# Graph network with attention layers and relational message passing over sorted edges

A Trainium2 kernel in raw Bass, and a series of changes to it. Each change is traced through the code, then its result is given.

The kernel runs two attention layers and then three relational layers over 512 tiles of 128 edge slots, taken as 256 pairs in 32 trips of eight. In relational layer 0 the tensor engine computes a pair's edge weights into `bank[slot % 2]`, the scalar engine copies them into `ewst`, and SP stores `ewst` to `ew_d` for the later layers. The vector engine multiplies the weights with gathered rows into `prod`, the scalar engine applies a Relu into `msg`, the tensor engine sums `msg` against the one-hot `oh`, and the vector engine adds the sums into `racc`. Semaphores that count pairs order these engines, and a slot of a two-slot buffer is rewritten only after waits that cover its last use. After each relational layer the vector engine builds the output rows in `orow`, which lies on the same bytes of `rows` as `ewst`.

## The inputs

The reference program's inputs, by name, type and shape:

~~~text
x: float32 [3125, 256]
src: int32 [53125]
dst: int32 [53125]
edge_attr_32: float32 [53125, 32]
edge_type_3: int32 [53125]
L0_gnn_w1q: float32 [256, 256]
L0_gnn_b1q: float32 [256]
L0_gnn_w1k: float32 [256, 256]
L0_gnn_b1k: float32 [256]
L0_gnn_w1v: float32 [256, 256]
L0_gnn_b1v: float32 [256]
L0_gnn_w1s: float32 [256, 256]
L0_gnn_b1s: float32 [256]
L0_gnn_g1: float32 [256]
L0_gnn_be1: float32 [256]
L0_gnn_w2q: float32 [256, 256]
L0_gnn_b2q: float32 [256]
L0_gnn_w2k: float32 [256, 256]
L0_gnn_b2k: float32 [256]
L0_gnn_w2v: float32 [256, 256]
L0_gnn_b2v: float32 [256]
L0_gnn_w2s: float32 [256, 256]
L0_gnn_b2s: float32 [256]
L0_gnn_g2: float32 [256]
L0_gnn_be2: float32 [256]
L1_gnn_W: float32 [3, 3, 256, 256]
L1_gnn_root: float32 [3, 256, 256]
L1_gnn_bias: float32 [3, 256]
L1_gnn_nn_w: float32 [256, 32]
L1_gnn_nn_b: float32 [256]
~~~

## The kernel

This version passes the check below. Parts that the changes do not touch are left out, as marked.

~~~python
from contextlib import ExitStack
import concourse.bass as bass
from concourse import mybir
ALU = mybir.AluOpType
ACT = mybir.ActivationFunctionType
AX = mybir.AxisListType
F32 = mybir.dt.float32
BF16 = mybir.dt.bfloat16
I32 = mybir.dt.int32
P = 128
N, D = 3125, 256
E = 53125
HEADS, HD = 4, 64
VW = HD + 1
ND = 32
NREL = 3
W = 32
NW = -(-N // W)
NT = -(-N // P)
WPT = P // W
NWP = NT * WPT
NP = NT * P
NTAIL = N - (NT - 1) * P
T = (E + NW * (P - 1)) // P
U = 8
TU = 2 * U
Q = 4
QUADS = TU // Q
RL = 4
TRIPS = T // TU
PAIRS = T // 2
EP, EJ = 128, 416
EW = E // EP
ELAST = E - EP * EW
CG = 4
G = EJ // CG
GU = 4
GTRIPS = G // GU
REC = 36
C_SRC, C_DL, C_SEG = ND, ND + 1, ND + 2
SEG = NREL * W
KVW = D + HEADS * VW
UC = 64
PADS = 16
ER = 4
NUC = T // UC
EO = 8
NB = -(-NP // 512)
DG = 5
HG, OG = 5, 4
EPS = 1e-5
SCALE = HD ** -0.5
MASKED, RESTART, KEEP = 1e30, 1e29, -1e30
assert 0 < NT < TRIPS and UC % PADS == 0 and P * PADS <= N and NT % HG == 0 and NT % DG == 0 and (NT - 1) % OG == 0
assert EW == EJ - 1 and 0 < ELAST < EP and G % GU == 0 and T == TRIPS * TU and G == GTRIPS * GU and NWP > NW and T % P == 0
class Count:
    def __init__(self, sem):
        self.sem, self.n = sem, 0
    def inc(self, instruction, by=1):
        instruction.then_inc(self.sem, by)
        self.n += by
        return self.n
def live(trip, u, lag):
    return not isinstance(trip, int) or 0 <= trip * U + u - lag < PAIRS
def run_steps(eng, lag, step):
    for u in range(U):
        step(0, u)
    with eng.Fori(1, TRIPS) as trip:
        for u in range(U):
            step(trip, u)
    for u in range(lag):
        step(TRIPS, u)
def run_node_steps(eng, lag, step):
    for u in range(U):
        step(0, u, True)
    with eng.Fori(1, NT) as trip:
        for u in range(U):
            step(trip, u, True)
    with eng.Fori(NT, TRIPS) as trip:
        for u in range(U):
            step(trip, u, False)
    for u in range(lag):
        step(TRIPS, u, False)
def tile_of(trip, u, lag):
    return trip * U + (u - lag), (u - lag) % U, trip if u >= lag else trip - 1
def quads_before(trip, u):
    return trip * (QUADS // 2) + u // 4
def wait_freed(eng, sem, value):
    if not isinstance(value, int) or value > 0:
        eng.wait_ge(sem, value)
def build(nc, a, out):
    ctx = ExitStack()
    with ctx:
        def sb(name, shape, dt):
            return ctx.enter_context(nc.sbuf_tensor(name, shape, dt))
        def sem(name):
            return ctx.enter_context(nc.semaphore(name))
        def dram(name, shape, dt=F32):
            return nc.dram_tensor(name, shape, dt, kind="Internal").ap()
# ... lines 100 to 102 left out
        kv_d = [dram(f"kv_rows{l}", (NP, KVW)) for l in range(2)]
        ew_d = dram("edge_weights", (PAIRS, P, 2 * D))
        h_d = [dram(f"h_rows{l}", (NP, D)) for l in range(3)]
        ident = sb("ident", [P, P], F32)
# ... lines 107 to 132 left out
        REGION = 2 * NP + NWP * P + NWP * VW
# ... lines 134 to 142 left out
        racc = region[:, 0:2 * NREL * NP].rearrange("p (s n) -> p s n", n=NP)
        assert 2 * NREL * NP <= at and 2 * UC * REC <= NWP * VW and NT * D <= NWP * VW
        gring = sb("gring", [P, TU // 2, KVW], F32)
        gring_ht = ht_flat[:, 0:TU // 2 * KVW].rearrange("p (u k) -> p u k", k=KVW)
        gring_r = gring[:, :, :].rearrange("p u k -> p (u k)")[:, 0:TU * D].rearrange("p (u f) -> p u f", f=D)
        def kv_slot(i):
            return gring[:, i, :] if i < TU // 2 else gring_ht[:, i - TU // 2, :]
        xr = sb("xr", [P, 3, D], F32)
        rows = sb("rows", [P, 2 * KVW], F32)
        kvrow = rows[:, :].rearrange("p (s k) -> p s k", s=2)
        orow = rows[:, 0:4 * D].rearrange("p (s f) -> p s f", s=4)
        ewst = rows[:, 0:4 * D].rearrange("p (s f) -> p s f", s=2)
        hrow, hts = xr[:, 0, :], xr[:, 1, :].rearrange("p (c n) -> p c n", c=2)
        base = ht_flat[:, :].rearrange("p (i f) -> p i f", f=D)
# ... lines 157 to 159 left out
        def sort_space(n, dt=F32):
            space = region[0:EP, sort_at[0]:sort_at[0] + n]
            sort_at[0] += n
            return space if dt == F32 else space.bitcast(dt)
        dst_e, typ_e, src_e, int_e = (sort_space(EJ, I32) for _ in range(4))
        row_e = sort_space(EJ, I32)
# ... lines 166 to 199 left out
        def ring_space(n):
            space = rings[:, ring_at[0]:ring_at[0] + n]
            ring_at[0] += n
            return space
# ... lines 204 to 213 left out
        oh = ring_space(2 * Q * SEG).rearrange("p (h t s) -> p h t s", h=2, t=Q)
        prod = ring_space(2 * 2 * D).rearrange("p (s f) -> p s f", s=2)
        msg = ring_space(2 * 2 * D).rearrange("p (s f) -> p s f", s=2)
        def ew_slot(i):
            return eat_flat[:, i, :] if i < 2 else ewst[:, i - 2, :]
        cnt_t = ring_space(NWP)[0:SEG, :]
        inv_t = ring_space(NREL * NT).rearrange("p (r i) -> p r i", i=NT)
        ln_at = [0]
        def ln_space(k):
            space = prod[:, :, :].rearrange("p s f -> p (s f)")[:, ln_at[0]:ln_at[0] + NT * k]
            ln_at[0] += NT * k
            return space.rearrange("p (i k) -> p i k", k=k)
# ... lines 226 to 232 left out
        bank = [ctx.enter_context(nc.psum_tensor(f"bank{i}", [P, 512], F32)) for i in range(8)]
# ... lines 234 to 271 left out
        s_eat = [sem(f"s_eat{i}") for i in range(2)]
        s_oh, s_ew, s_prod, s_msg, s_sp, s_racc, s_rc = (sem(n) for n in ("s_oh", "s_ew", "s_prod", "s_msg", "s_sp", "s_racc", "s_rc"))
        s_clr = sem("s_clr")
        s_dn = sem("s_dn")
        s_dv = sem("s_dv")
        s_htp = sem("s_htp")
        s_ht = sem("s_ht")
        s_hrow = sem("s_hrow")
        s_root = sem("s_root")
        s_base = sem("s_base")
        s_ewc = sem("s_ewc")
        s_ewo = [sem(f"s_ewo{i}") for i in range(2)]
        s_ewl = [sem(f"s_ewl{i}") for i in range(ER)]
        s_ho = [[sem(f"s_ho{l}_{i}") for i in range(4)] for l in range(2)]
        s_ln = sem("s_ln")
        s_out = sem("s_out")
        pool_n, vec_n = Count(s_pool), Count(s_vec)
        events = {}
        def event(name):
            if name not in events:
                events[name] = sem("e_" + name)
            return events[name]
        ROWSTEPS = 8
        NPROJ = [NT + 2 * 2 * NB + NT, 2 * 2 * NB + NT]
        LAG_S, LAG_WT, LAG_O, LAG_ACC = 1, 2, 3, 4
        LAG_RELU, LAG_SUM, LAG_RACC = 1, 1, 2
        ADDS = 2
        STEPD = NREL
        U_ROWS, U_ROOT, U_BASE = 2, 4, 6
        def gpsimd_program(g):
            def step(ins):
                return pool_n.inc(ins)
            step(g.memset(ident[:, :], 0.0))
            step(g.memset(before[:, :], 1.0))
            step(g.memset(ones_b[:, :], 1.0))
            step(g.memset(ones_f[:, :], 1.0))
            step(g.memset(ones_w[:, :], 1.0))
            step(g.memset(zeros_b[:, :], 0.0))
            step(g.memset(src_i[:, T:T + TU], 0))
            g.memset(dst_e[:, EW:EJ], NW * W).then_inc(event("no_edge"), 1)
            g.memset(typ_e[:, EW:EJ], 0).then_inc(event("no_edge"), 1)
            g.memset(src_e[:, EW:EJ], 0).then_inc(event("no_edge"), 1)
            step(g.memset(nnwt[:, :], 0.0))
            step(g.iota(iota_w[:, :, :], pattern=[[1, NW], [0, CG]], base=0, channel_multiplier=0,
                        allow_small_or_imprecise_dtypes=True))
            step(g.iota(iota_seg[:, :], pattern=[[1, SEG]], base=0, channel_multiplier=0,
                        allow_small_or_imprecise_dtypes=True))
# ... lines 319 to 338 left out
            def scatter(trip, slot, cut=False):
                g.wait_ge(s_sea[slot], 16 * (trip + (2 if cut else 1)))
                g.wait_ge(s_stage, 2 * (trip * GU + slot) + 2)
                g.sem_inc(s_gate)
                for c in range(CG):
                    n = ELAST if cut and c == CG - 1 else EP
                    g.indirect_dma_start(
                        out=rec_d, out_offset=bass.IndirectOffsetOnAxis(ap=stage_row[0:n, slot, c:c + 1], axis=0),
                        in_=stage[0:n, slot, c, :], in_offset=None).then_inc(s_scat[slot], 16)
# ... lines 348 to 354 left out
            def gather_layer(seq, rows, slot_rows, used, used_base):
                indices = seq * (1 + TRIPS * QUADS)
                def step(trip, u):
                    quad = u // 2
                    if u % 2 == 0:
                        g.wait_ge(s_idx, indices + 1 if isinstance(trip, int) else indices + 1 + (trip - 1) * QUADS + quad + 1)
                    if not isinstance(trip, int):
                        g.wait_ge(used, used_base + trip * U + u - U + 1)
                    elif seq == 1 and u == U // 2:
                        g.wait_ge(s_proj, sum(NPROJ))
                    g.sem_inc(s_gate)
                    for k in range(2):
                        i = 2 * u + k
                        g.indirect_dma_start(
                            out=slot_rows(i), out_offset=None, in_=rows,
                            in_offset=bass.IndirectOffsetOnAxis(ap=gidx[:, quad, i % Q:i % Q + 1], axis=0)).then_inc(s_g[u], 16)
                run_steps(g, 0, step)
            def divide(l):
                g.wait_ge(event("rden"), l + 1)
                for i in range(0, NWP, DG * WPT):
                    w = slice(i, i + DG * WPT)
                    g.tensor_tensor(acc[:, w, 0:HD], acc[:, w, 0:HD],
                                    rden[:, w].unsqueeze(2).to_broadcast([P, DG * WPT, HD]), ALU.mult).then_inc(event("divided"), 1)
            for l in range(2):
# ... lines 379 to 387 left out
                if l:
                    g.wait_ge(s_o, l * PAIRS)
                g.sem_inc(s_gate)
                gather_layer(l, kv_d[l], kv_slot, s_o, l * PAIRS)
                divide(l)
            g.wait_ge(event("normed"), 2 * NB)
# ... lines 394 to 399 left out
            for l in range(3):
                if l == 0:
                    g.wait_ge(s_h, 16 * (NT // HG))
                else:
                    for i in range(4):
                        g.wait_ge(s_ho[l - 1][i], 16 * len(range(i, NT, 4)))
                g.wait_ge(s_o, 2 * PAIRS)
                if l:
                    g.wait_ge(s_prod, l * PAIRS)
                g.sem_inc(s_gate)
                gather_layer(2 + l, h_d[l], lambda i: gring_r[:, i, :], s_prod, l * PAIRS)
                if l < 2:
                    for i in range(NT):
                        g.wait_ge(s_dn, l * NT + i + 1)
                        g.memset(racc[:, :, i * P:(i + 1) * P], 0.0).then_inc(s_clr, 1)
        def windows(engine, pair, table, unit):
            w = nc.values_load_multi_w_load_instructions(
                table[0:1, bass.ds(2 * pair, Q)], engines=(engine,), min_val=0, max_val=NW * unit,
                skip_runtime_bounds_check_because="the table counts the windows that end before a tile, of which there are NW")[1]
            return {0: w[0:2], 1: w[2:4]}
        def next_indices(copy, slot, r):
            copy(gidx[:, slot // 2, :], src_i[:, bass.ds((r + 1) * TU + slot // 2 * Q, Q)]).then_inc(s_idx, 1)
        def sync_program(sp):
# ... lines 423 to 431 left out
            def weights(slot, k, w, done):
                sp.dma_start(wts[:, slot, k, :, :], w.rearrange("(c p) n -> p c n", p=P)).then_inc(done, 16)
# ... lines 434 to 445 left out
            def load_rows(i, sem_used, used):
                tail = i == NT - 1
                slot = 2 if tail else i % 2
                if used is not None:
                    sp.wait_ge(sem_used, used)
                n = NTAIL if tail else P
                sp.dma_start(xr[0:n, slot, :], a["x"][i * P:i * P + n, :]).then_inc(s_xr[slot], 16)
            sp.wait_ge(event("cleared"), 1)
            for i in range(NT):
                load_rows(i, s_proj, i - 1 if 2 <= i < NT - 1 else None)
            for l in range(2):
                kv_base = NT if l == 0 else NPROJ[0]
                for i in range(NT):
                    sp.wait_ge(s_pev, kv_base + i + 1)
# ... lines 460 to 472 left out
                def step(trip, u):
                    t = trip * TU + 2 * u
                    if u % 2 == 0:
                        b = u // 2 % 2
                        wait_freed(sp, s_mask, (l * TRIPS + trip) * QUADS + u // 2 - 1)
                        sp.dma_start(dlb[:, b, :], dlt_d[bass.ds(t, Q), :].rearrange("t p -> (t p)")
                                     .partition_broadcast(P)).then_inc(s_dlb[b], 16)
                run_steps(sp, 0, step)
            sp.wait_ge(s_o, 2 * PAIRS)
            for i in range(NT):
                if i >= TU:
                    sp.wait_ge(s_add, ADDS * 2 * NT + i - TU + 1)
                n = NTAIL if i == NT - 1 else P
                sp.dma_start(gring_r[0:n, i % TU, :], a["x"][i * P:i * P + n, :]).then_inc(s_x2[i % TU], 16)
            for l in range(2):
# ... lines 488 to 491 left out
            for l in range(3):
                def attributes(trip, u):
                    quad = u // 2
                    wait_freed(sp, s_ew, trip * U + u - 2)
                    sp.dma_start(eat[0:ND, quad % 2, :, :],
                                 eat_d[bass.ds(trip, 1), :, quad * P:(quad + 1) * P]
                                 .rearrange("o (q j) e -> (o j) q e", q=Q)).then_inc(s_eat[quad % 2], 16)
                def store_weights(trip, u):
                    p, slot, r = tile_of(trip, u, 1)
                    sp.wait_ge(s_ewc, p + 1)
                    sp.dma_start(ew_d[bass.ds(p, 1), :, :].rearrange("o p f -> (o p) f"), ewst[:, slot % 2, :])\
                        .then_inc(s_ewo[slot % 2], 16)
                def load_weights(trip, u):
                    p = trip * U + u
                    wait_freed(sp, s_prod, l * PAIRS + p - ER + 1)
                    sp.dma_start(ew_slot(u % ER), ew_d[bass.ds(p, 1), :, :].rearrange("o p f -> (o p) f"))\
                        .then_inc(s_ewl[u % ER], 16)
                def step(trip, u, nodes):
                    if l == 0:
                        if u % 2 == 0 and live(trip, u, 0):
                            attributes(trip, u)
                        if live(trip, u, 1):
                            store_weights(trip, u)
                    else:
                        load_weights(trip, u)
                    if nodes and u == 0:
                        wait_freed(sp, s_htp, l * NT + trip)
                        sp.dma_start(hrow, h_d[l][bass.ds(trip * P, P), :]).then_inc(s_hrow, 16)
# ... lines 520 to 524 left out
                else:
                    for i in range(4):
                        sp.wait_ge(s_ho[l - 1][i], 16 * len(range(i, NT, 4)))
                    for i in range(2):
                        sp.wait_ge(s_ewo[i], 16 * PAIRS // 2)
                    sp.wait_ge(s_ew, PAIRS)
                run_node_steps(sp, 1 if l == 0 else 0, step)
                if l < 2:
                    for i in range(NT):
# ... lines 534 to 543 left out
        def load_relational(sp, l):
            if l == 0:
                sp.wait_ge(s_proj, sum(NPROJ))
            if l == 2:
                sp.wait_ge(s_dn, NT)
            for r in range(NREL):
                sp.dma_start(wts[:, l % 2, r, :, :], a["L1_gnn_W"][l, r, :, :].rearrange("(c p) n -> p c n", p=P))\
                    .then_inc(s_wr[l], 16)
            sp.dma_start(wts[:, l % 2, NREL, :, :], a["L1_gnn_root"][l, :, :].rearrange("(c p) n -> p c n", p=P))\
                .then_inc(s_wr[l], 16)
        def tensor_program(pe):
# ... lines 555 to 557 left out
            def count(trip, slot):
                pe.wait_ge(s_ohw, trip * GU + slot + 1)
                pe.matmul(cnt.rearrange("p (c w) -> p c w", c=CG), ones_b[0:EP, :], onehot_w[:, slot, :, :],
                          start=False, stop=False).then_inc(s_cntw, 1)
# ... lines 562 to 599 left out
            for l in range(2):
                project(pe, l)
                if l == 0:
# ... lines 603 to 618 left out
                    pe.wait_ge(event("dlt"), 1)
                else:
                    pe.wait_ge(s_pev, sum(NPROJ))
                attention_tiles(pe, l)
# ... lines 623 to 637 left out
            for l in range(3):
                if l == 0:
                    pe.wait_ge(event("nnwt"), 1)
                    pe.wait_ge(s_clr, 3)
                else:
                    pe.wait_ge(s_dv, STEPD * l * NT)
                pe.wait_ge(s_wr[l], 16 * (NREL + 1))
# ... lines 645 to 664 left out
        def project(pe, l):
            job = sum(NPROJ[:l])
            def free(job):
                if job >= 4:
                    pe.wait_ge(s_pev, job - 3)
                return bank[job % 4]
            if l == 0:
                for i in range(NT):
                    slot = 2 if i == NT - 1 else i % 2
                    pe.wait_ge(s_xr[slot], 16 * (1 if slot == 2 else i // 2 + 1))
                    b = free(job)
                    for c in range(2):
# ... lines 677 to 699 left out
        def attention_tiles(pe, l):
            at = l * PAIRS
            def step(trip, u):
                if live(trip, u, LAG_S):
                    p, slot, r = tile_of(trip, u, LAG_S)
                    pe.wait_ge(s_qa, at + p + 1)
                    pe.wait_ge(s_qd, at + p + 1)
                    pe.wait_ge(s_kt, at + p + 1)
                    wait_freed(pe, s_top, 2 * (at + p - 1))
                    for k in range(2):
                        for c in range(2):
                            ins = pe.matmul(bank[2 + slot % 2][c * 2 * W:(c + 1) * 2 * W, k * P:(k + 1) * P],
                                            qs[:, 2 * (slot % RL) + k, c, :], kt[:, slot % 2, k, c * P:(c + 1) * P],
                                            start=True, stop=True)
                    ins.then_inc(s_sc, 1)
                if live(trip, u, 0):
                    p, slot, r = tile_of(trip, u, 0)
                    pe.wait_ge(s_g[slot], 32 * (l * TRIPS + r + 1))
                    wait_freed(pe, s_kt, at + p - 1)
                    for k in range(2):
                        for c in range(2):
                            ins = pe.transpose(bank[slot % 2][:, (2 * k + c) * P:(2 * k + c + 1) * P],
                                               kv_slot(2 * slot + k)[:, c * P:(c + 1) * P], ident[:, :])
                    ins.then_inc(s_ktp, 1)
                if live(trip, u, LAG_WT):
                    p, slot, r = tile_of(trip, u, LAG_WT)
                    pe.wait_ge(s_e, at + p + 1)
                    wait_freed(pe, s_es, at + p - 1)
                    for k in range(2):
                        ins = pe.transpose(bank[4 + slot % 2][:, k * P:(k + 1) * P], et[:, 2 * (slot % RL) + k, 0:P], ident[:, :])
                    ins.then_inc(s_ep, 1)
                if live(trip, u, LAG_O):
                    p, slot, r = tile_of(trip, u, LAG_O)
                    pe.wait_ge(s_es, at + p + 1)
                    wait_freed(pe, s_acc, 2 * (at + p - 1))
                    for k in range(2):
                        for h in range(HEADS):
                            ins = pe.matmul(bank[6 + slot % 2][h * W:(h + 1) * W, k * VW:(k + 1) * VW],
                                            es[:, slot % 2, k, h * W:(h + 1) * W],
                                            kv_slot(2 * slot + k)[:, D + h * VW:D + (h + 1) * VW], start=True, stop=True)
                    ins.then_inc(s_o, 1)
            run_steps(pe, LAG_O, step)
        def relation_tiles(pe, l):
            at = l * PAIRS
            def step(trip, u, nodes):
                if l == 0 and live(trip, u, 0):
                    p, slot, r = tile_of(trip, u, 0)
                    b = slot // 2 % 2
                    if slot % 2 == 0:
                        pe.wait_ge(s_eat[b], 16 * (quads_before(r, slot) + 1))
                    wait_freed(pe, s_ewc, p - 1)
                    for k in range(2):
                        ins = pe.matmul(bank[slot % 2][:, k * D:(k + 1) * D], eat[:, b, 2 * (slot % 2) + k, :], nnwt[:, :],
                                        start=True, stop=True)
                    ins.then_inc(s_ew, 1)
                if nodes and u == U_ROWS:
                    pe.wait_ge(s_hrow, 16 * (l * NT + trip + 1))
                    wait_freed(pe, s_ht, l * NT + trip)
                    for c in range(2):
                        ins = pe.transpose(bank[2][:, c * P:(c + 1) * P], hrow[:, c * P:(c + 1) * P], ident[:, :])
                    ins.then_inc(s_htp, 1)
                if nodes and u == U_ROOT:
                    pe.wait_ge(s_ht, l * NT + trip + 1)
                    wait_freed(pe, s_base, l * NT + trip)
                    for c in range(2):
                        ins = pe.matmul(bank[3][:, 0:D], hts[:, c, :], wts[:, l % 2, NREL, c, :], start=c == 0, stop=c == 1)
                    ins.then_inc(s_root, 1)
                if live(trip, u, LAG_SUM):
                    p, slot, r = tile_of(trip, u, LAG_SUM)
                    if slot % 2 == 0:
                        pe.wait_ge(s_oh, QUADS * (l * TRIPS + r) + slot // 2 + 1)
                    pe.wait_ge(s_msg, at + p + 1)
                    wait_freed(pe, s_racc, 2 * (at + p - RL + 1))
                    b = bank[RL + slot % RL]
                    for k in range(2):
                        one = oh[:, slot // 2 % 2, 2 * (slot % 2) + k, :]
                        if l == 0:
                            pe.matmul(b[0:SEG, 4 * SEG + k:4 * SEG + k + 1], one, ones_f[:, :], start=True, stop=True)
                        for c in range(2):
                            ins = pe.matmul(b[:, (2 * k + c) * SEG:(2 * k + c + 1) * SEG],
                                            msg[:, slot % 2, (2 * k + c) * P:(2 * k + c + 1) * P], one, start=True, stop=True)
                    ins.then_inc(s_sp, 1)
            run_node_steps(pe, LAG_SUM, step)
        def scalar_program(act):
            ea_v = a["edge_attr_32"][0:EP * EW, :].rearrange("(p j) c -> p j c", p=EP)
            def staging(trip, slot, cut=False):
# ... lines 786 to 788 left out
                if cut:
                    act.dma_start(stage[:, slot, 0:CG - 1, 0:ND], ea_v[:, g * CG:EW, :]).then_inc(s_sea[slot], 16)
                    act.dma_start(stage[0:ELAST, slot, CG - 1, 0:ND], a["edge_attr_32"][EP * EW:E, :]).then_inc(s_sea[slot], 16)
                else:
                    act.dma_start(stage[:, slot, :, 0:ND], ea_v[:, bass.ds(g * CG, CG), :]).then_inc(s_sea[slot], 16)
                act.wait_ge(s_row, ROWSTEPS * (g + 1))
# ... lines 795 to 805 left out
                if b >= EO:
                    act.wait_ge(s_eato[b % EO], 16 * (b // EO))
                act.copy(eat_out[:, b % EO, :], bank[b % 4][:, :]).then_inc(s_eatc, 1)
                act.wait_ge(s_eatc, b + 1)
                act.dma_start(eat_d[b, :, :], eat_out[:, b % EO, :]).then_inc(s_eato[b % EO], 16)
            for l in range(2):
                attention_acts(act, l)
                act.wait_ge(event("var"), l + 1)
                act.activation(bn_t[:, :, 1], bn_t[:, :, 0], ACT.Sqrt).then_inc(event("std"), 1)
                act.wait_ge(event("affine"), l + 1)
                act.wait_ge(s_proj, sum(NPROJ[:l + 1]))
                for nb in range(NB):
                    block = slice(nb * 512, min(NP, (nb + 1) * 512))
                    for c in range(2):
                        ins = act.activation(ht[:, c, block], st[:, c, block], ACT.Identity, bias=bn_t[:, c, 3:4],
                                             scale=bn_t[:, c, 2:3])
                    ins.then_inc(event("normed"), 1)
            act.wait_ge(event("ln_var"), 1)
            act.activation(ln_sd[:, :, 1], ln_sd[:, :, 0], ACT.Sqrt).then_inc(event("ln_std"), 1)
            for l in range(3):
                def relation_step(trip, u, nodes):
                    if l == 0 and live(trip, u, 0):
                        p, slot, r = tile_of(trip, u, 0)
                        act.wait_ge(s_ew, p + 1)
                        if not isinstance(trip, int) or slot >= 2:
                            act.wait_ge(s_ewo[slot % 2], 16 * (r * (U // 2) + slot // 2))
                        act.copy(ewst[:, slot % 2, :], bank[slot % 2][:, :]).then_inc(s_ewc, 1)
                    if live(trip, u, LAG_RELU):
                        p, slot, r = tile_of(trip, u, LAG_RELU)
                        act.wait_ge(s_prod, l * PAIRS + p + 1)
                        wait_freed(act, s_sp, l * PAIRS + p - 1)
                        act.activation(msg[:, slot % 2, :], prod[:, slot % 2, :], ACT.Relu).then_inc(s_msg, 1)
                    if nodes and u == U_ROWS:
                        n = l * NT + trip
                        act.wait_ge(s_htp, n + 1)
                        wait_freed(act, s_root, n)
                        act.copy(hts[:, :, :], bank[2][:, 0:2 * P].rearrange("p (c n) -> p c n", c=2)).then_inc(s_ht, 1)
                run_node_steps(act, LAG_RELU, relation_step)
            act.wait_ge(event("ln_var"), 2)
            act.activation(ln_sd[:, :, 1], ln_sd[:, :, 0], ACT.Sqrt).then_inc(event("ln_std"), 1)
        def queries(slot, k, w):
            return qs[:, 2 * (slot % RL) + k, :, :], qblk[:, bass.ds(w, 1), :, :].rearrange("p o c m -> p (o c) m")
        def attention_acts(act, l):
            at = l * PAIRS
            pair_w = {}
            act.wait_ge(event("tables"), l + 1)
            act.wait_ge(s_pev, sum(NPROJ[:l + 1]))
            def step(trip, u):
                if live(trip, u, 0):
                    p, slot, r = tile_of(trip, u, 0)
                    if slot % 2 == 0:
                        pair_w.update(windows(mybir.EngineType.Activation, p, win_i, 1))
                    wait_freed(act, s_sc, at + p - RL + 1)
                    act.copy(*queries(slot, 0, pair_w[slot % 2][0])).then_inc(s_qa, 1)
                    act.wait_ge(s_ktp, at + p + 1)
                    if slot % 2:
                        next_indices(act.copy, slot, r)
                    wait_freed(act, s_sc, at + p - 1)
                    act.copy(kt[:, slot % 2, :, :].rearrange("p k m -> p (k m)"), bank[slot % 2][:, :]).then_inc(s_kt, 1)
                if live(trip, u, LAG_S):
                    p, slot, r = tile_of(trip, u, LAG_S)
                    wait_freed(act, s_acc, 2 * (at + p - RL + 1))
                    for k in range(2):
                        act.wait_ge(s_top, 2 * (at + p) + k + 1)
                        ins = act.activation(et[:, 2 * (slot % RL) + k, :], xs[:, 2 * (slot % 2) + k, :], ACT.Exp,
                                             bias=ntop[:, 2 * slot + k:2 * slot + k + 1], scale=-1.0)
                    ins.then_inc(s_e, 1)
                if live(trip, u, LAG_WT):
                    p, slot, r = tile_of(trip, u, LAG_WT)
                    act.wait_ge(s_ep, at + p + 1)
                    wait_freed(act, s_o, at + p - 1)
                    act.copy(es[:, slot % 2, :, :].rearrange("p k m -> p (k m)"), bank[4 + slot % 2][:, 0:2 * P]).then_inc(s_es, 1)
            run_steps(act, LAG_WT, step)
        def vector_program(v):
            def step(ins):
                return vec_n.inc(ins)
            def after():
                v.wait_ge(s_vec, vec_n.n)
            def tell(name, ins):
                ins.then_inc(event(name), 1)
                told[name] = told.get(name, 0) + 1
                v.wait_ge(event(name), told[name])
# ... lines 888 to 902 left out
            def one_hot(trip, slot):
                g = trip * GU + slot
                v.tensor_tensor(onehot_packed[:, slot, :, :],
                                win_f[:, bass.ds(g * CG, CG)].unsqueeze(1).to_broadcast([EP, NW, CG]),
                                iota_w[:, :, :], ALU.is_equal).then_inc(s_ohw, 1)
            def count_step(trip, slot):
                if not isinstance(trip, int):
                    v.wait_ge(s_cntw, trip * GU + slot - GU + 1)
                one_hot(trip, slot)
# ... lines 912 to 980 left out
            for l in range(2):
                projected(v, tell, l)
                if l == 0:
# ... lines 984 to 999 left out
                    after()
                else:
                    v.wait_ge(event("acc_cleared"), 1)
                attended(v, l)
# ... lines 1004 to 1036 left out
            def ln_stats(i):
                stats_of[i] = step(v.bn_stats(ln_st[:, i, :], x1[:, i, :]))
            def ln_aggregate(i):
                v.wait_ge(s_vec, stats_of[i])
                step(v.bn_aggr(ln_mv[:, i, :], ln_st[:, i, :]))
# ... lines 1042 to 1044 left out
                v.tensor_tensor(x1[:, i, :], bank[i % 2][:, 0:D], gring_r[:, i % TU, :], ALU.add).then_inc(s_add, 1)
                if i:
                    v.wait_ge(s_add, ADDS * 2 * NT + i)
                    ln_stats(i - 1)
                if i > 1:
                    ln_aggregate(i - 2)
            v.wait_ge(s_add, ADDS * 2 * NT + NT)
            ln_stats(NT - 1)
            for i in (NT - 2, NT - 1):
                ln_aggregate(i)
            layer_norm(v, step, after, tell, 0)
            v.wait_ge(s_clr, 3)
            for l in range(3):
                related(v, l)
                if l == 0:
                    v.wait_ge(event("cnt"), 1)
                    step(v.tensor_scalar(inv_t[:, :, :].rearrange("p r i -> p (r i)"), bank[7][:, 0:NREL * NT], 1.0, None, ALU.max))
                    after()
                    step(v.reciprocal(inv_t[:, :, :], inv_t[:, :, :]))
                    after()
                v.wait_ge(s_base, (l + 1) * NT)
                if l == 0:
                    for i in range(2):
                        v.wait_ge(s_ewo[i], 16 * PAIRS // 2)
                for i in range(NT):
                    n = l * NT + i
                    b = 2 * (n % 2)
                    v.wait_ge(s_dn, n + 1)
                    if l < 2 and i >= 4:
                        v.wait_ge(s_ho[l][i % 4], 16 * (i // 4))
                    o = orow[:, i % 4, :]
                    for r in range(NREL):
                        p = bank[b + r // 2][:, r % 2 * D:(r % 2 + 1) * D]
                        if r:
                            v.wait_ge(s_dv, STEPD * n + r)
                        v.scalar_tensor_tensor(o, p, inv_t[:, r, i:i + 1], o if r else base[:, i, :], ALU.mult, ALU.add)\
                            .then_inc(s_dv, 1)
                    if l == 2:
                        if i:
                            v.wait_ge(s_vec, residual)
                            ln_stats(i - 1)
                        if i > 1:
                            ln_aggregate(i - 2)
                        v.wait_ge(s_dv, STEPD * (n + 1))
                        residual = step(v.tensor_tensor(x1[:, i, :], x1[:, i, :], o, ALU.add))
# ... lines 1090 to 1094 left out
        def layer_norm(v, step, after, tell, n):
            after()
            tell("ln_var", v.tensor_scalar(ln_sd[:, :, 0], ln_mv[:, :, 1], EPS, None, ALU.add))
            v.wait_ge(event("ln_std"), n + 1)
            step(v.reciprocal(ln_sd[:, :, 1], ln_sd[:, :, 1]))
            after()
            for i in range(NT):
                v.tensor_scalar(x1[:, i, :], x1[:, i, :], ln_mv[:, i, 0:1], ln_sd[:, i, 1:2], ALU.subtract, ALU.mult)\
                    .then_inc(s_ln, 1)
# ... lines 1104 to 1147 left out
        def first_indices(v):
            v.tensor_copy(gidx[:, :, :].rearrange("p q i -> p (q i)"), src_i[:, 0:TU]).then_inc(s_idx, 1)
        def attended(v, l):
            at = l * PAIRS
            pair_w, query_w = {}, {}
            v.wait_ge(s_pev, sum(NPROJ[:l + 1]))
            def old_top(p, slot, k):
                i = 2 * slot + k
                wait_freed(v, s_top, 2 * (at + p) + k)
                v.tensor_tensor(xs[:, 2 * (slot % 2) + k, P:P + 1], ntop[:, (i - 1) % TU:(i - 1) % TU + 1],
                                restart_t[:, i:i + 1], ALU.max).then_inc(s_old, 1)
# ... lines 1159 to 1170 left out
            def add_sums(p, slot, k):
                if k == 0:
                    v.wait_ge(s_o, at + p + 1)
                wait_freed(v, s_acc, 2 * (at + p) + k)
                o = acc_flat[:, bass.ds(pair_w[slot % 2][k], VW)]
                v.scalar_tensor_tensor(o, o, et[:, 2 * (slot % RL) + k, P:P + 1],
                                       bank[6 + slot % 2][:, k * VW:(k + 1) * VW], ALU.mult, ALU.add).then_inc(s_acc, 1)
            def step(trip, u):
                scored, summed = live(trip, u, LAG_S), live(trip, u, LAG_ACC)
                ps, slot_s, rs = tile_of(trip, u, LAG_S)
                pa, slot_a, ra = tile_of(trip, u, LAG_ACC)
                if live(trip, u, 0):
                    p, slot, r = tile_of(trip, u, 0)
                    if slot % 2 == 0:
                        query_w.update(windows(mybir.EngineType.DVE, p, win_i, 1))
                    wait_freed(v, s_sc, at + p - RL + 1)
                    v.tensor_copy(*queries(slot, 1, query_w[slot % 2][1])).then_inc(s_qd, 1)
                if summed and slot_a % 2 == 0:
                    pair_w.update(windows(mybir.EngineType.DVE, pa, win_v, VW))
                if scored:
                    if slot_s == 0:
                        v.tensor_copy(restart_t[:, :], restart[:, bass.ds(rs * TU, TU)]).then_inc(s_rst, 1)
                        v.wait_ge(s_rst, l * TRIPS + rs + 1)
                    wait_freed(v, s_e, at + ps - 1)
                    old_top(ps, slot_s, 0)
                if summed:
                    add_sums(pa, slot_a, 0)
                if scored:
                    new_top(ps, slot_s, rs, 0)
                if summed:
                    add_sums(pa, slot_a, 1)
                if scored:
                    old_top(ps, slot_s, 1)
                if u % 2 == 0 and live(trip, u, 0):
                    b = u // 2 % 2
                    v.wait_ge(s_dlb[b], 16 * (quads_before(l * TRIPS + trip, u) + 1))
                    v.tensor_scalar(mask[:, b, :, :].rearrange("p t e -> p (t e)"), dlb[:, b, :], part_dl[:, 0:1], MASKED,
                                    ALU.not_equal, ALU.mult).then_inc(s_mask, 1)
                if scored:
                    new_top(ps, slot_s, rs, 1)
            run_steps(v, LAG_ACC, step)
        def related(v, l):
            at = l * PAIRS
            pair_w = {}
            def step(trip, u, nodes):
                if u % 2 == 0 and live(trip, u, 0):
                    b = u // 2 % 2
                    wait_freed(v, s_sp, at + trip * U + u - 2)
                    v.tensor_tensor(oh[:, b, :, :],
                                    seg_f[:, bass.ds(trip * TU + 2 * u, Q)].unsqueeze(2).to_broadcast([P, Q, SEG]),
                                    iota_seg[:, :].unsqueeze(1).to_broadcast([P, Q, SEG]), ALU.is_equal).then_inc(s_oh, 1)
                if live(trip, u, 0):
                    p, slot, r = tile_of(trip, u, 0)
                    v.wait_ge(s_g[slot], 32 * ((2 + l) * TRIPS + r + 1))
                    if l == 0:
                        v.wait_ge(s_ewc, p + 1)
                    else:
                        v.wait_ge(s_ewl[slot % ER], 16 * (((l - 1) * TRIPS + r) * (U // ER) + slot // ER + 1))
                    wait_freed(v, s_msg, at + p - 1)
                    v.tensor_tensor(prod[:, slot % 2, :], ewst[:, slot % 2, :] if l == 0 else ew_slot(slot % ER),
                                    gring_r[:, 2 * slot:2 * slot + 2, :].rearrange("p k f -> p (k f)"), ALU.mult).then_inc(s_prod, 1)
                    if slot % 2:
                        next_indices(v.tensor_copy, slot, r)
                if live(trip, u, LAG_RACC):
                    p, slot, r = tile_of(trip, u, LAG_RACC)
                    b = bank[RL + slot % RL]
                    v.wait_ge(s_sp, at + p + 1)
                    if slot % 2 == 0:
                        pair_w.update(windows(mybir.EngineType.DVE, p, win_i, 1))
                    for k, w in enumerate(pair_w[slot % 2]):
                        if l == 0:
                            wait_freed(v, s_rc, 2 * (at + p) + k)
                            c = cnt_t[:, bass.ds(w, 1)]
                            v.tensor_tensor(c, c, b[0:SEG, 4 * SEG + k:4 * SEG + k + 1], ALU.add).then_inc(s_rc, 1)
                        wait_freed(v, s_racc, 2 * (at + p) + k)
                        if l and k == 0 and isinstance(trip, int) and p == 0:
                            v.wait_ge(s_clr, 3 + l * NT)
                        o = racc[:, :, bass.ds(w * W, W)]
                        v.tensor_tensor(o, o, b[:, 2 * k * SEG:2 * (k + 1) * SEG].rearrange("p (s d) -> p s d", d=W), ALU.add)\
                            .then_inc(s_racc, 1)
                if nodes and u == U_BASE:
                    v.wait_ge(s_root, l * NT + trip + 1)
                    v.tensor_tensor(base[:, bass.ds(trip, 1), :].rearrange("p o f -> p (o f)"), bank[3][:, 0:D], bias_r[:, l, :],
                                    ALU.add).then_inc(s_base, 1)
            first_indices(v)
            run_node_steps(v, LAG_RACC, step)
        block = ctx.enter_context(nc.Block())
        @block.gpsimd
        def _(g):
            gpsimd_program(g)
        @block.sync
        def _(sp):
            sync_program(sp)
        @block.tensor
        def _(pe):
            tensor_program(pe)
        @block.scalar
        def _(act):
            scalar_program(act)
        @block.vector
        def _(v):
            vector_program(v)
def kernel(**inputs):
# ... lines 1274 to 1278 left out
    for name, value in inputs.items():
        array = np.ascontiguousarray(value)
        arrays["in_" + name] = array
        aps[name] = nc.dram_tensor("in_" + name, array.shape, mybir.dt.from_np(array.dtype), kind="ExternalInput").ap()
    out = nc.dram_tensor("out", (N, D), F32, kind="ExternalOutput").ap()
# ... lines 1284 to 1286 left out
~~~

## The check

Each version is built for the chip and then run in the instruction-level simulator with its race detector on. The run must end, and the outputs must be finite and agree with the reference within bounds. A version can fail by a data race (a PSUM bank conflict among them), a semaphore race, a deadlock, NaN or inf, wrong values, a read of memory that it has not written, or a refusal by the build. The simulator fills memory that was never written with NaN and refuses most reads of bytes that still belong to an earlier tile.

## Change 1, to the kernel above

~~~diff
--- before.py
+++ after.py
@@ -294,7 +294,7 @@
         ROWSTEPS = 8
         NPROJ = [NT + 2 * 2 * NB + NT, 2 * 2 * NB + NT]
         LAG_S, LAG_WT, LAG_O, LAG_ACC = 1, 2, 3, 4
-        LAG_RELU, LAG_SUM, LAG_RACC = 1, 1, 2
+        LAG_SUM, LAG_RACC = 1, 2
         ADDS = 2
         STEPD = NREL
         U_ROWS, U_ROOT, U_BASE = 2, 4, 6
@@ -824,23 +824,21 @@
             act.activation(ln_sd[:, :, 1], ln_sd[:, :, 0], ACT.Sqrt).then_inc(event("ln_std"), 1)
             for l in range(3):
                 def relation_step(trip, u, nodes):
-                    if l == 0 and live(trip, u, 0):
-                        p, slot, r = tile_of(trip, u, 0)
+                    p, slot, r = tile_of(trip, u, 0)
+                    if l == 0:
                         act.wait_ge(s_ew, p + 1)
                         if not isinstance(trip, int) or slot >= 2:
                             act.wait_ge(s_ewo[slot % 2], 16 * (r * (U // 2) + slot // 2))
                         act.copy(ewst[:, slot % 2, :], bank[slot % 2][:, :]).then_inc(s_ewc, 1)
-                    if live(trip, u, LAG_RELU):
-                        p, slot, r = tile_of(trip, u, LAG_RELU)
-                        act.wait_ge(s_prod, l * PAIRS + p + 1)
-                        wait_freed(act, s_sp, l * PAIRS + p - 1)
-                        act.activation(msg[:, slot % 2, :], prod[:, slot % 2, :], ACT.Relu).then_inc(s_msg, 1)
+                    act.wait_ge(s_prod, l * PAIRS + p + 1)
+                    wait_freed(act, s_sp, l * PAIRS + p - 1)
+                    act.activation(msg[:, slot % 2, :], prod[:, slot % 2, :], ACT.Relu).then_inc(s_msg, 1)
                     if nodes and u == U_ROWS:
                         n = l * NT + trip
                         act.wait_ge(s_htp, n + 1)
                         wait_freed(act, s_root, n)
                         act.copy(hts[:, :, :], bank[2][:, 0:2 * P].rearrange("p (c n) -> p c n", c=2)).then_inc(s_ht, 1)
-                run_node_steps(act, LAG_RELU, relation_step)
+                run_node_steps(act, 0, relation_step)
             act.wait_ge(event("ln_var"), 2)
             act.activation(ln_sd[:, :, 1], ln_sd[:, :, 0], ACT.Sqrt).then_inc(event("ln_std"), 1)
         def queries(slot, k, w):
@@ -1063,9 +1061,6 @@
                     step(v.reciprocal(inv_t[:, :, :], inv_t[:, :, :]))
                     after()
                 v.wait_ge(s_base, (l + 1) * NT)
-                if l == 0:
-                    for i in range(2):
-                        v.wait_ge(s_ewo[i], 16 * PAIRS // 2)
                 for i in range(NT):
                     n = l * NT + i
                     b = 2 * (n % 2)
~~~

The change applies the Relu in `relation_step` to the same pair whose edge weights the step copies, instead of the pair before, and removes the layer-0 waits on `s_ewo` that preceded the `orow` writes. Two things are to be checked: whether the waits on `s_prod`, `s_msg` and `s_sp` form no cycle, and whether every store out of `ewst` has finished before `orow` is written.

In step `p` of layer 0 the scalar engine first copies into `ewst`, raising `s_ewc` to `p + 1`, and then waits for `s_prod` at `p + 1`. The multiply of pair `p` needs that copy and `s_msg` at `p - 1`, the Relu of step `p - 2`. The Relu of `p` also needs `s_sp` at `p - 1`, the sums of pair `p - 2`, which themselves need `s_msg` at `p - 1`, an earlier `s_oh`, and `s_racc` at `2 * (p - 5)`. Every wait points to an earlier instruction, so there is no cycle.

`ewst` and `orow` are both `rows[:, 0:4 * D]`, and `orow[:, 0, :]` is half of `ewst[:, 0, :]`. With 256 pairs each slot is stored 128 times, so `s_ewo[0]` ends at 2048. The scalar engine's wait before copying pair 254 is 16 * (31 * 4 + 3) = 2032, which covers stores through pair 252.

SP issues the store of pair 254 after that copy. The vector engine's first write to `o` now stands behind `s_base` and `s_dn`, and neither counts a store. That DMA can still be reading the slot when `scalar_tensor_tensor` overwrites it.

Verdict: it fails with a data race.

Result: the version failed with a data race.

~~~text
RaceCondition: Single-core race (core 0)
WRITE(rows) without proper synchronization with prior op READ(rows) that updates s_ewo0 to 2048, but this WRITE only waited on s_ewo0 >= 2032. The prior op is SDMA packets on HWDGE queue of SP (qSPDynamicHW) engines 0,1,2,3,4,5,6,7,8,9,10,11,12,13,14,15 (#824 on engine 0).
Prior Instruction I-1893 :  SP DMACopy out=[dt.float32@edge_weights_set:R[SP_tmp_1891][[512, 128], [1, 512]], R64[SP_bcreg1_lo:SP_bcreg1_hi]] in=[dt.float32@rows_set:[[1032, 128], [1, 512]], R64[SP_bcreg1_lo:SP_bcreg1_hi]] queue=qSPDynamicHW mode=Copy oob_is_err=True cce_op=AluOpType.bypass single_packet=False ant_dge_precooked=True  update:S[s_ewo0]+=16
[cut]
~~~

## Change 2, to the kernel above

~~~diff
--- before.py
+++ after.py
@@ -294,7 +294,7 @@
         ROWSTEPS = 8
         NPROJ = [NT + 2 * 2 * NB + NT, 2 * 2 * NB + NT]
         LAG_S, LAG_WT, LAG_O, LAG_ACC = 1, 2, 3, 4
-        LAG_RELU, LAG_SUM, LAG_RACC = 1, 1, 2
+        LAG_SUM, LAG_RACC = 1, 2
         ADDS = 2
         STEPD = NREL
         U_ROWS, U_ROOT, U_BASE = 2, 4, 6
@@ -747,6 +747,7 @@
                     b = slot // 2 % 2
                     if slot % 2 == 0:
                         pe.wait_ge(s_eat[b], 16 * (quads_before(r, slot) + 1))
+                    wait_freed(pe, s_prod, p - 1)
                     wait_freed(pe, s_ewc, p - 1)
                     for k in range(2):
                         ins = pe.matmul(bank[slot % 2][:, k * D:(k + 1) * D], eat[:, b, 2 * (slot % 2) + k, :], nnwt[:, :],
@@ -824,23 +825,21 @@
             act.activation(ln_sd[:, :, 1], ln_sd[:, :, 0], ACT.Sqrt).then_inc(event("ln_std"), 1)
             for l in range(3):
                 def relation_step(trip, u, nodes):
-                    if l == 0 and live(trip, u, 0):
-                        p, slot, r = tile_of(trip, u, 0)
+                    p, slot, r = tile_of(trip, u, 0)
+                    if l == 0:
                         act.wait_ge(s_ew, p + 1)
                         if not isinstance(trip, int) or slot >= 2:
                             act.wait_ge(s_ewo[slot % 2], 16 * (r * (U // 2) + slot // 2))
                         act.copy(ewst[:, slot % 2, :], bank[slot % 2][:, :]).then_inc(s_ewc, 1)
-                    if live(trip, u, LAG_RELU):
-                        p, slot, r = tile_of(trip, u, LAG_RELU)
-                        act.wait_ge(s_prod, l * PAIRS + p + 1)
-                        wait_freed(act, s_sp, l * PAIRS + p - 1)
-                        act.activation(msg[:, slot % 2, :], prod[:, slot % 2, :], ACT.Relu).then_inc(s_msg, 1)
+                    act.wait_ge(s_prod, l * PAIRS + p + 1)
+                    wait_freed(act, s_sp, l * PAIRS + p - 1)
+                    act.activation(msg[:, slot % 2, :], prod[:, slot % 2, :], ACT.Relu).then_inc(s_msg, 1)
                     if nodes and u == U_ROWS:
                         n = l * NT + trip
                         act.wait_ge(s_htp, n + 1)
                         wait_freed(act, s_root, n)
                         act.copy(hts[:, :, :], bank[2][:, 0:2 * P].rearrange("p (c n) -> p c n", c=2)).then_inc(s_ht, 1)
-                run_node_steps(act, LAG_RELU, relation_step)
+                run_node_steps(act, 0, relation_step)
             act.wait_ge(event("ln_var"), 2)
             act.activation(ln_sd[:, :, 1], ln_sd[:, :, 0], ACT.Sqrt).then_inc(event("ln_std"), 1)
         def queries(slot, k, w):
@@ -1063,9 +1062,6 @@
                     step(v.reciprocal(inv_t[:, :, :], inv_t[:, :, :]))
                     after()
                 v.wait_ge(s_base, (l + 1) * NT)
-                if l == 0:
-                    for i in range(2):
-                        v.wait_ge(s_ewo[i], 16 * PAIRS // 2)
                 for i in range(NT):
                     n = l * NT + i
                     b = 2 * (n % 2)
@@ -1223,11 +1219,11 @@
                     p, slot, r = tile_of(trip, u, 0)
                     v.wait_ge(s_g[slot], 32 * ((2 + l) * TRIPS + r + 1))
                     if l == 0:
-                        v.wait_ge(s_ewc, p + 1)
+                        v.wait_ge(s_ew, p + 1)
                     else:
                         v.wait_ge(s_ewl[slot % ER], 16 * (((l - 1) * TRIPS + r) * (U // ER) + slot // ER + 1))
                     wait_freed(v, s_msg, at + p - 1)
-                    v.tensor_tensor(prod[:, slot % 2, :], ewst[:, slot % 2, :] if l == 0 else ew_slot(slot % ER),
+                    v.tensor_tensor(prod[:, slot % 2, :], bank[slot % 2][:, :] if l == 0 else ew_slot(slot % ER),
                                     gring_r[:, 2 * slot:2 * slot + 2, :].rearrange("p k f -> p (k f)"), ALU.mult).then_inc(s_prod, 1)
                     if slot % 2:
                         next_indices(v.tensor_copy, slot, r)
~~~

The change runs the Relu without a lag, lets `related` multiply straight from `bank[slot % 2]` in layer 0, adds an `s_prod` wait before the edge-weight matmuls and drops the `s_ewo` waits before the `orow` writes. Two things are to be checked: whether every store out of `ewst` has finished before `orow` is written, and whether all accesses to `bank[slot % 2]` are properly ordered.

Each slot of `ewst` is stored 128 times, so each `s_ewo[i]` ends at 16 * 128 = 2048. The largest value the scalar engine waits for on `s_ewo[0]`, before copying pair 254, is 16 * (31 * 4 + 3) = 2032, and the store of pair 254 follows that copy. `orow` lies on the same bytes, and the waits left before its first write, on `cnt`, `s_base` and `s_dn`, count no store. This is a fault, but it lies behind all 256 pairs of the layer.

The matmuls of pair `p` wait for `s_prod` and `s_ewc` at `p - 1`, so both readers of pair `p - 2` are done with `bank[slot % 2]`. The two readers of one pair remain. At pair 0 both `act.copy` and the multiply wait for `s_ew` at 1. There the scalar engine waits on `s_prod` only after its copy, and the multiply's `s_msg` threshold is -1 and skipped.

Both read 512 fp32 columns of `bank[0]` on 128 partitions. The Trainium skill's PSUM page counts a ScalarE read against a VectorE read of one bank and quadrant as a collision, so pair 0 already conflicts.

Verdict: it fails with a data race.

Result: the version failed with a data race.

~~~text
PsumBankConflict: PSUM bank conflict (core 0): Activation READ(bank0) and the earlier DVE READ(bank0) both use PSUM bank 0, partitions 0-31, and nothing orders them: the earlier instruction is DVE instruction #6504 and engine Activation is only synchronized with DVE instructions through #6501. Two engines may not access one 2048-byte PSUM bank within the same 32-partition quadrant at the same time, reads included and whether or not their bytes overlap (here partitions 0-127 on DVE and 0-127 on Activation): the bank is one single-ported RAM per partition and the hardware does not arbitrate. On trn2 the NEFF runs to completion and NRT reports TRAINIUM_NC_ERROR_TYPE_PSUM_COLLISION (NRT_EXEC_COMPLETED_WITH_ERR, code 1004), a colliding read can return corrupted data and a colliding Activation or DVE write is mostly dropped; measured for every pairing of a PE write, an Activation read or write and a DVE read or write in one block, clean across quadrants and across banks. Order the two with a semaphore wait, or put them on different banks. (neuron-cc's scheduler fences such pairs, in a pass concourse does not run; Tile serializes the accesses to each PSUM bank.)
[cut]
~~~

## Change 3, to the kernel above

~~~diff
--- before.py
+++ after.py
@@ -294,7 +294,7 @@
         ROWSTEPS = 8
         NPROJ = [NT + 2 * 2 * NB + NT, 2 * 2 * NB + NT]
         LAG_S, LAG_WT, LAG_O, LAG_ACC = 1, 2, 3, 4
-        LAG_RELU, LAG_SUM, LAG_RACC = 1, 1, 2
+        LAG_SUM, LAG_RACC = 1, 2
         ADDS = 2
         STEPD = NREL
         U_ROWS, U_ROOT, U_BASE = 2, 4, 6
@@ -824,23 +824,21 @@
             act.activation(ln_sd[:, :, 1], ln_sd[:, :, 0], ACT.Sqrt).then_inc(event("ln_std"), 1)
             for l in range(3):
                 def relation_step(trip, u, nodes):
-                    if l == 0 and live(trip, u, 0):
-                        p, slot, r = tile_of(trip, u, 0)
+                    p, slot, r = tile_of(trip, u, 0)
+                    if l == 0:
                         act.wait_ge(s_ew, p + 1)
                         if not isinstance(trip, int) or slot >= 2:
                             act.wait_ge(s_ewo[slot % 2], 16 * (r * (U // 2) + slot // 2))
                         act.copy(ewst[:, slot % 2, :], bank[slot % 2][:, :]).then_inc(s_ewc, 1)
-                    if live(trip, u, LAG_RELU):
-                        p, slot, r = tile_of(trip, u, LAG_RELU)
-                        act.wait_ge(s_prod, l * PAIRS + p + 1)
-                        wait_freed(act, s_sp, l * PAIRS + p - 1)
-                        act.activation(msg[:, slot % 2, :], prod[:, slot % 2, :], ACT.Relu).then_inc(s_msg, 1)
+                    act.wait_ge(s_prod, l * PAIRS + p + 1)
+                    wait_freed(act, s_sp, l * PAIRS + p - 1)
+                    act.activation(msg[:, slot % 2, :], prod[:, slot % 2, :], ACT.Relu).then_inc(s_msg, 1)
                     if nodes and u == U_ROWS:
                         n = l * NT + trip
                         act.wait_ge(s_htp, n + 1)
                         wait_freed(act, s_root, n)
                         act.copy(hts[:, :, :], bank[2][:, 0:2 * P].rearrange("p (c n) -> p c n", c=2)).then_inc(s_ht, 1)
-                run_node_steps(act, LAG_RELU, relation_step)
+                run_node_steps(act, 0, relation_step)
             act.wait_ge(event("ln_var"), 2)
             act.activation(ln_sd[:, :, 1], ln_sd[:, :, 0], ACT.Sqrt).then_inc(event("ln_std"), 1)
         def queries(slot, k, w):
~~~

The change makes each `relation_step` apply the Relu to the current pair rather than the previous one, and removes `LAG_RELU` with its trailing step. Two things are to be checked: whether `act.copy` overwrites `ewst[slot % 2]` only after the multiply of the pair two earlier has read it, and whether the waits on `s_ewc`, `s_prod`, `s_msg` and `s_sp` can always be met in the new order.

The scalar engine runs its steps in order, and step `p - 1` contains `act.wait_ge(s_prod, l * PAIRS + p + 1)` for its own pair, which in layer 0 is a wait for `s_prod` at `p`. That covers multiplies 0 to `p - 1`. The copy of step `p` is issued after it, so the multiply of pair `p - 2` has finished reading `ewst[slot % 2]`. The slot's other reader is the store: for pair 10, trip 1 and slot 2, the wait is 16 * (4 + 1) = 80, the five stores of pairs 0, 2, 4, 6 and 8.

In step `p` the copy raises `s_ewc` to `p + 1` before the wait on `s_prod`, so the multiply of `p` is not held by the Relu of `p`. That multiply also needs `s_msg` at `p - 1`, set in scalar step `p - 2`.

The Relu's `s_sp` at `p - 1` means the sums of pair `p - 2`. The tensor engine issues them in its step `p - 1`, where they need `s_msg` at `p - 1`, again scalar step `p - 2`. Without a lag, 32 trips of eight steps give exactly 256 Relus, so the last sums find `s_msg` at 256.

Verdict: it passes the check.

Result: the version passed the check.

## Change 4, on top of change 3

~~~diff
--- before.py
+++ after.py
@@ -1225,7 +1225,7 @@
                     else:
                         v.wait_ge(s_ewl[slot % ER], 16 * (((l - 1) * TRIPS + r) * (U // ER) + slot // ER + 1))
                     wait_freed(v, s_msg, at + p - 1)
-                    v.tensor_tensor(prod[:, slot % 2, :], ewst[:, slot % 2, :] if l == 0 else ew_slot(slot % ER),
+                    v.tensor_tensor(prod[:, slot % 2, :], bank[slot % 2][:, :] if l == 0 else ew_slot(slot % ER),
                                     gring_r[:, 2 * slot:2 * slot + 2, :].rearrange("p k f -> p (k f)"), ALU.mult).then_inc(s_prod, 1)
                     if slot % 2:
                         next_indices(v.tensor_copy, slot, r)
~~~

The change makes the layer-0 multiply in `related` take the edge weights from `bank[slot % 2]` in PSUM instead of `ewst`, with all waits left as they were. Two things are to be checked: whether the matmuls in `relation_tiles` rewrite `bank[slot % 2]` only after that multiply has read it, and whether the wait on `s_ewc` keeps the multiply apart from the `act.copy` of the same bank.

In step `p - 1` the tensor engine issues the sums of pair `p - 2`, and `pe.wait_ge(s_msg, at + p + 1)` for that pair asks for `p - 1`. The Relu that raises `s_msg` to `p - 1` ran after `s_prod` had reached `p - 1`, which is the completed multiply of pair `p - 2`. The matmuls of pair `p` stand in step `p`, behind that wait, so `bank[slot % 2]` is rewritten after the multiply has read it. For pair 2, step 1 waits for `s_msg` at 1. `s_ewc` at `p - 1` covers the copy in the same way.

The multiply waits for `s_ewc` at `p + 1`. The increment is attached to `act.copy`, and the Trainium skill's PSUM page states that an update on the engine instruction fires on completion, so the two reads of one bank do not overlap.

The next copy from that bank belongs to pair `p + 2`. It follows the Relu of pair `p + 1`, which waited for `s_prod` at `p + 2`, past the multiply of `p`. Only one input of the multiply is in PSUM; `gring_r` is in SBUF.

Verdict: it passes the check.

Result: the version passed the check.

## Change 5, on top of change 3

~~~diff
--- before.py
+++ after.py
@@ -747,6 +747,7 @@
                     b = slot // 2 % 2
                     if slot % 2 == 0:
                         pe.wait_ge(s_eat[b], 16 * (quads_before(r, slot) + 1))
+                    wait_freed(pe, s_prod, p - 1)
                     wait_freed(pe, s_ewc, p - 1)
                     for k in range(2):
                         ins = pe.matmul(bank[slot % 2][:, k * D:(k + 1) * D], eat[:, b, 2 * (slot % 2) + k, :], nnwt[:, :],
~~~

The change adds a wait on `s_prod` in `relation_tiles` before the layer-0 edge-weight matmuls, ahead of the existing wait on `s_ewc`. Two things are to be checked: whether `s_prod` can reach `p - 1` without any instruction that the tensor engine issues after this wait, and whether the threshold `p - 1` names the intended pair both in the first trip and inside the `Fori` loops.

Before the tensor engine reaches step `p`, its step `p - 1` has passed `pe.wait_ge(s_msg, at + p + 1)` for pair `p - 2`, a wait for `s_msg` at `p - 1`. The Relu that brings `s_msg` there is issued after `act.wait_ge(s_prod, l * PAIRS + p + 1)` for the same pair, so `s_prod` already stands at `p - 1` or more. Semaphore counts only rise here, so the new wait is met when it is reached and depends on nothing the tensor engine issues afterwards. At pair 2, for example, step 1 has waited for the Relu of pair 0, behind the multiply of pair 0, and the new threshold is 1.

The wait stands under `l == 0`, where the pair count starts at 0, and `s_prod` rises once per multiply, so `p - 1` counts multiplies 0 to `p - 2`. In trip 0 the thresholds for pairs 0 and 1 are -1 and 0, which `wait_freed` skips. Inside `Fori` the value is no `int`, so the wait is always emitted, with `trip * U + u - 1` at least 7. In the trailing step `live(TRIPS, 0, 0)` compares 256 with 256 and emits nothing.

Verdict: it passes the check.

Result: the version passed the check.
